# Transformer layer with attention and block-quantised gated feed-forward network

A Trainium2 kernel in raw Bass, and a series of changes to it. Each change is traced through the code, then its result is given.

The kernel is written as phases, each a block in which every engine it uses runs its own instruction stream and semaphore waits order the streams. The projection phase computes queries, keys and values on the tensor engine and splits the first two into three parts stored in DRAM. The attention phase walks 64 heads over three rotating slots of Q, K and V. While one head is scored, exponentiated and multiplied with its values, the row maxima of the next heads are found by units of matmul and reduction, and PSUM tensor ps_t serves in turn the transposed maxima and the transposed outputs. The merge phase copies heads into a two-half buffer, transposes them, applies the output weights and adds the residual; the feed-forward phase quantises its activations in blocks of 16 around two matmul stages.

## The inputs

The reference program's inputs, by name, type and shape:

~~~text
L0_attn_x: float32 [4, 2048, 256]
L0_attn_w_qkv: float32 [768, 256]
L0_attn_w_out: float32 [256, 256]
L0_ffn_w_gate: float32 [704, 256]
L0_ffn_w_up: float32 [704, 256]
L0_ffn_w_down: float32 [256, 704]
~~~

## The kernel

This version passes the check below. Parts that the changes do not touch are left out, as marked.

~~~python
from contextlib import ExitStack
import numpy as np
import concourse.bass as bass
from concourse import mybir
ALU = mybir.AluOpType
ACT = mybir.ActivationFunctionType
AX = mybir.AxisListType
F32 = mybir.dt.float32
BF16 = mybir.dt.bfloat16
I32 = mybir.dt.int32
P = 128
D = 256
I = 704
H = 16
DH = 16
B, S = 4, 2048
KT = S // P
NT = B * KT
KD = D // P
FC = 6
BLK = 16
HW = I // 2
LAST = I - (FC - 1) * P
EPS = 1e-5
EXPONENT = 0x7F800000
ROUNDER = 1.5 * 2.0**22
SHRINK = 1.0 + 2.0**-22
TINY = 1e-12
def blocks_of(ap):
    return ap.rearrange("p (b k) -> p b k", k=BLK)
def spread(scale, width):
    return scale.unsqueeze(2).broadcast_to([P, width // BLK, BLK])
def staged(eng, step, n, back, ahead, unroll=2):
    lo = -(-(back + 2) // unroll) * unroll
    hi = lo + (n - ahead - lo) // unroll * unroll
    for i in range(-ahead, lo):
        step(i, i % unroll, lambda k, i=i: 0 <= i + k < n)
    with eng.Fori(lo, hi - unroll + 1, unroll) as i:
        for u in range(unroll):
            step(i + u, u, lambda k: True)
    for i in range(hi, n + back):
        step(i, i % unroll, lambda k, i=i: 0 <= i + k < n)
class Memory:
    pass
def weights_phase(nc, m, x, w_qkv, w_out, w_gate, w_up, w_down):
    GU = 2 * I // P
    W1, W2 = GU * D, KD * I
    with ExitStack() as ctx:
        def sb(name, shape, dt=F32):
            return ctx.enter_context(nc.sbuf_tensor(name, shape, dt))
        def sem(name):
            return ctx.enter_context(nc.semaphore(name))
        raw = sb("w_raw", [P, W1 + W2])
        gu, dn = raw[:, 0:W1], raw[:, W1:W1 + W2]
        gu3 = gu.rearrange("p (r d) -> p r d", d=D)
        dn3 = dn.rearrange("p (r i) -> p r i", i=I)
        qkv_raw = sb("qkv_raw", [P, 6, D])
        out_raw = sb("out_raw", [P, KD, D])
        scaled = m.va[:, 0:W1 + W2]
        rounder = m.va[:, W1 + W2:2 * (W1 + W2)]
        NB = (W1 + W2) // BLK
        amax, scale, inv = (sb(n, [P, NB]) for n in ("w_amax", "w_scale", "w_inv"))
        ps = ctx.enter_context(nc.psum_tensor("w_ps", [P, 8, 512], F32))
        ffn_loaded, proj_loaded = sem("ffn_w_loaded"), sem("proj_w_loaded")
        x_loaded = [sem(f"x_loaded{b}") for b in range(B)]
        ident_zero, ident_ready = sem("ident_zero"), sem("ident_ready")
        dve_step = sem("w_dve_step")
        quantised = sem("w_quantised")
        turned, kept_a, kept_v = sem("w_turned"), sem("w_kept_act"), sem("w_kept_dve")
        x_stats = sem("x_stats")
        jobs = []
        for k in range(KD):
            for r in range(0, 6, 4):
                n = min(4, 6 - r)
                jobs.append(([qkv_raw[:, r + j, k * P:(k + 1) * P] for j in range(n)],
                             m.w_qkvT[:, k, r * P:(r + n) * P], P))
            jobs.append(([out_raw[:, j, k * P:(k + 1) * P] for j in range(KD)], m.w_outT[:, k, :], P))
        first_quantised = len(jobs)
        for k in range(KD):
            for r in range(0, GU, 4):
                n = min(4, GU - r)
                jobs.append(([gu3[:, r + j, k * P:(k + 1) * P] for j in range(n)],
                             m.w_guT[:, k, r * P:(r + n) * P], P))
        for c in range(FC):
            rows = P if c < FC - 1 else LAST
            jobs.append(([dn3[:, j, c * P:c * P + rows] for j in range(KD)], m.w_dnT[0:rows, c, :], rows))
        with nc.Block() as block:
            @block.sync
            def _(sp):
                half = I - (I // P) * P
                full = I // P
                sp.dma_start(gu3[:, 0:full, :], w_gate[0:full * P, :].rearrange("(r p) d -> p r d", p=P)).then_inc(ffn_loaded, 16)
                sp.dma_start(gu3[0:half, full, :], w_gate[full * P:I, :]).then_inc(ffn_loaded, 16)
                sp.dma_start(gu3[half:P, full, :], w_up[0:half, :]).then_inc(ffn_loaded, 16)
                sp.dma_start(gu3[:, full + 1:GU, :], w_up[half:I, :].rearrange("(r p) d -> p r d", p=P)).then_inc(ffn_loaded, 16)
                sp.dma_start(dn3, w_down.rearrange("(r p) i -> p r i", p=P)).then_inc(ffn_loaded, 16)
                sp.dma_start(qkv_raw[:], w_qkv.rearrange("(r p) d -> p r d", p=P)).then_inc(proj_loaded, 16)
                sp.dma_start(out_raw[:], w_out.rearrange("(r p) d -> p r d", p=P)).then_inc(proj_loaded, 16)
                for b in range(B):
                    sp.dma_start(m.x[:, b * KT:(b + 1) * KT, :], x[b].rearrange("(p k) d -> p k d", k=KT)).then_inc(x_loaded[b], 16)
            @block.gpsimd
            def _(pool):
                nc.gpsimd.memset(m.ident[:], 0.0).then_inc(ident_zero, 1)
                nc.gpsimd.memset(m.ident_bf[:], 0.0).then_inc(ident_zero, 1)
                pool.wait_ge(ident_zero, 2)
                for t in (m.ident, m.ident_bf):
                    nc.gpsimd.affine_select(out=t[:], in_=t[:], compare_op=ALU.not_equal, fill=1.0, base=0,
                                            pattern=[[-1, P]], channel_multiplier=1).then_inc(ident_ready, 1)
            @block.tensor
            def _(pe):
                pe.wait_ge(ident_ready, 2)
                pe.wait_ge(proj_loaded, 32)
                for j, (pieces, _, rows) in enumerate(jobs):
                    if j == first_quantised:
                        pe.wait_ge(quantised, 1)
                    if j >= 8:
                        pe.wait_ge((kept_a, kept_v)[j % 2], (j - 8) // 2 + 1)
                    for k, piece in enumerate(pieces):
                        last = nc.tensor.transpose(ps[0:rows, j % 8, k * P:(k + 1) * P], piece, m.ident[:])
                    last.then_inc(turned, 1)
            @block.scalar
            def _(act):
                for j, (pieces, to, rows) in enumerate(jobs):
                    if j % 2 == 0:
                        act.wait_ge(turned, j + 1)
                        nc.scalar.copy(to, ps[0:rows, j % 8, 0:len(pieces) * P]).then_inc(kept_a, 1)
            @block.vector
            def _(dve):
                n = [0]
                def link(ins):
                    n[0] += 1
                    ins.then_inc(dve_step, 1)
                    dve.wait_ge(dve_step, n[0])
                W = W1 + W2
                dve.wait_ge(ffn_loaded, 80)
                link(nc.vector.tensor_reduce(amax[:], blocks_of(raw[:]), AX.X, ALU.max, apply_absolute_value=True))
                nc.vector.tensor_scalar(scale[:], amax[:], 1.0 / 6.0, TINY, ALU.mult, ALU.max).then_inc(dve_step, 1)
                n[0] += 1
                link(nc.vector.tensor_scalar(inv[:], amax[:], SHRINK / 6.0, TINY, ALU.mult, ALU.max))
                link(nc.vector.reciprocal(inv[:], inv[:]))
                link(nc.vector.tensor_tensor(blocks_of(scaled), blocks_of(raw[:]), spread(inv[:], W), ALU.mult))
                link(nc.vector.tensor_scalar(rounder.bitcast(I32), scaled.bitcast(I32), EXPONENT, None, ALU.bitwise_and))
                link(nc.vector.tensor_scalar(rounder, rounder, 1.0, ROUNDER, ALU.max, ALU.mult))
                link(nc.vector.tensor_tensor(scaled, scaled, rounder, ALU.add))
                link(nc.vector.tensor_tensor(scaled, scaled, rounder, ALU.subtract))
                nc.vector.tensor_tensor(blocks_of(raw[:]), blocks_of(scaled), spread(scale[:], W), ALU.mult).then_inc(quantised, 1)
                for j, (pieces, to, rows) in enumerate(jobs):
                    if j % 2:
                        dve.wait_ge(turned, j + 1)
                        nc.vector.tensor_copy(to, ps[0:rows, j % 8, 0:len(pieces) * P]).then_inc(kept_v, 1)
                for b in range(B):
                    dve.wait_ge(x_loaded[b], 16)
                    with dve.Fori(b * KT, (b + 1) * KT) as t:
                        nc.vector.bn_stats(m.stats[:, t, :], m.x[:, t, :])
def norm_phase(nc, m, tag):
    with ExitStack() as ctx:
        def sb(name):
            return ctx.enter_context(nc.sbuf_tensor(f"{name}_{tag}", [P, NT], F32))
        mean, diff, var, root, corr = (sb(n) for n in ("mean", "diff", "var", "root", "corr"))
        dve_step = ctx.enter_context(nc.semaphore(f"norm_step_{tag}"))
        rooted = ctx.enter_context(nc.semaphore(f"rooted_{tag}"))
        VAR_STEPS = 7
        mean_e, m2_e, mean_o, m2_o = (m.stats[:, :, k] for k in (1, 2, 4, 5))
        with nc.Block() as block:
            @block.vector
            def _(dve):
                n = [0]
                def link(ins):
                    n[0] += 1
                    ins.then_inc(dve_step, 1)
                    dve.wait_ge(dve_step, n[0])
                link(nc.vector.tensor_tensor(mean[:], mean_e, mean_o, ALU.add))
                link(nc.vector.tensor_scalar(mean[:], mean[:], -0.5, None, ALU.mult))
                link(nc.vector.tensor_tensor(diff[:], mean_e, mean_o, ALU.subtract))
                link(nc.vector.tensor_tensor(diff[:], diff[:], diff[:], ALU.mult))
                link(nc.vector.tensor_tensor(var[:], m2_e, m2_o, ALU.add))
                link(nc.vector.scalar_tensor_tensor(out=var[:], in0=diff[:], scalar=D / 4.0, in1=var[:], op0=ALU.mult, op1=ALU.add))
                link(nc.vector.tensor_scalar(var[:], var[:], 1.0 / D, EPS, ALU.mult, ALU.add))
                dve.wait_ge(rooted, 1)
                link(nc.vector.reciprocal(m.rstd[:], root[:]))
                link(nc.vector.tensor_tensor(corr[:], var[:], m.rstd[:], ALU.mult))
                link(nc.vector.tensor_tensor(corr[:], corr[:], m.rstd[:], ALU.mult))
                link(nc.vector.tensor_scalar(corr[:], corr[:], -0.5, 1.5, ALU.mult, ALU.add))
                link(nc.vector.tensor_tensor(m.rstd[:], m.rstd[:], corr[:], ALU.mult))
                link(nc.vector.tensor_tensor(m.shift[:], mean[:], m.rstd[:], ALU.mult))
            @block.scalar
            def _(act):
                act.wait_ge(dve_step, VAR_STEPS)
                nc.scalar.activation(root[:], var[:], ACT.Sqrt).then_inc(rooted, 1)
def ffn_phase(nc, m, tag, out):
    with ExitStack() as ctx:
        def sb(name, shape, dt=F32):
            return ctx.enter_context(nc.sbuf_tensor(f"{name}_{tag}", shape, dt))
        def sem(name):
            return ctx.enter_context(nc.semaphore(f"{name}_{tag}"))
        def bank(name, shape):
            return ctx.enter_context(nc.psum_tensor(f"{name}_{tag}", shape, F32))
        XB, HB = D // BLK, I // BLK
# ... lines 199 to 220 left out
        Z_STEPS = 4
        M_STEPS = 2
        PZ_STEPS = 3
        H_STEPS = 10
        gate = ps_gu[:, 0:2, 0:HW]
        up = ps_gu[:, 2:4, 0:HW]
        def halves(ap):
            return ap.rearrange("p (a i) -> p a i", a=2)
        with nc.Block() as block:
            @block.scalar
            def _(act):
                def step(i, q, live):
                    if live(1):
                        act.wait_ge(zT_turned, i + 2)
                        if live(-1):
                            act.wait_ge(gu_done, i)
                        nc.scalar.copy(zT[:, 1 - q, :], ps_zT[:, 0:KD * P]).then_inc(zT_kept, 1)
                    if live(-2):
                        act.wait_ge(hT_turned, i - 1)
                        if live(-4):
                            act.wait_ge(dn_done, i - 3)
                        nc.scalar.copy(hT[:, q, 0:(FC - 1) * P], ps_hT[:, 0:(FC - 1) * P])
                        nc.scalar.copy(hT[0:LAST, q, (FC - 1) * P:], ps_hT[0:LAST, (FC - 1) * P:FC * P]).then_inc(hT_kept, 1)
                    if live(3):
                        if live(1):
                            act.wait_ge(z_scaled, i + 2)
                        nc.scalar.activation(z[:, 1 - q, :], m.x[:, i + 3, :], ACT.Identity,
                                             bias=m.shift[:, bass.ds(i + 3, 1)], scale=m.rstd[:, bass.ds(i + 3, 1)]).then_inc(z_ready, 1)
                    if live(0):
                        act.wait_ge(gu_done, i + 1)
                        if live(-1):
                            act.wait_ge(h_step, (i - 1) * H_STEPS + 1)
                        nc.scalar.activation(halves(silu[:]), gate, ACT.Silu).then_inc(silu_done, 1)
                staged(act, step, NT, 4, 3)
# ... lines 255 to 259 left out
                        def link(ins):
                            n[0] += 1
                            ins.then_inc(h_step, 1)
                            dve.wait_ge(h_step, i * H_STEPS + n[0])
# ... lines 264 to 302 left out
            @block.gpsimd
            def _(pool):
                def step(i, q, live):
                    if live(0):
                        pool.wait_ge(h_step, (i + 1) * H_STEPS)
                        if live(-2):
                            pool.wait_ge(hT_turned, i - 1)
                        nc.gpsimd.tensor_tensor(blocks_of(hq[:, q, :]), blocks_of(hr[:, q, :]), spread(hscale[:, q, :], I), ALU.mult).then_inc(hq_ready, 1)
                    if live(2):
                        pool.wait_ge(m_step, (i + 3) * M_STEPS)
                        nc.gpsimd.tensor_tensor(zr[:], zs[:, q, :], zM[:], ALU.add).then_inc(pool_z, 1)
                        pool.wait_ge(pool_z, (i + 2) * PZ_STEPS + 1)
                        nc.gpsimd.tensor_tensor(zr[:], zr[:], zM[:], ALU.subtract).then_inc(pool_z, 1)
                        pool.wait_ge(pool_z, (i + 2) * PZ_STEPS + 2)
                        if live(0):
                            pool.wait_ge(zT_turned, i + 1)
                        nc.gpsimd.tensor_tensor(blocks_of(zq[:, q, :]), blocks_of(zr[:]), spread(zscale[:, q, :], D), ALU.mult).then_inc(pool_z, 1)
                    if live(3):
                        pool.wait_ge(z_step, (i + 4) * Z_STEPS)
                        nc.gpsimd.tensor_tensor(blocks_of(zs[:, 1 - q, :]), blocks_of(z[:, 1 - q, :]), spread(zinv[:, 1 - q, :], D), ALU.mult).then_inc(z_scaled, 1)
                staged(pool, step, NT, 4, 3)
            @block.tensor
            def _(pe):
                def step(i, q, live):
# ... lines 327 to 333 left out
                    if live(-2):
# ... lines 335 to 337 left out
                        for c in range(FC):
                            rows = P if c < FC - 1 else LAST
                            last = nc.tensor.transpose(ps_hT[0:rows, c * P:(c + 1) * P], hq[:, q, c * P:c * P + rows], m.ident[:])
                        last.then_inc(hT_turned, 1)
# ... lines 342 to 350 left out
                    if live(-2):
# ... lines 352 to 354 left out
                        for c in range(FC):
                            rows = P if c < FC - 1 else LAST
                            last = nc.tensor.matmul(ps_dn[:, 0:D], hT[0:rows, q, c * P:(c + 1) * P], m.w_dnT[0:rows, c, :],
                                                    start=(c == 0), stop=(c == FC - 1))
                        last.then_inc(dn_done, 1)
                staged(pe, step, NT, 4, 3)
            if out is not None:
                @block.sync
                def _(sp):
                    G = 4
                    result = out.rearrange("b (p k) d -> b p k d", k=KT)
                    with sp.Fori(0, B) as b:
                        for j in range(KT // G):
                            sp.wait_ge(x_done, b * KT + (j + 1) * G)
                            sp.dma_start(result[b, :, j * G:(j + 1) * G, :],
                                         m.x[:, bass.ds(b * KT + j * G, G), :]).then_inc(stored, 16)
                    sp.wait_ge(stored, 16 * NT // G)
def project_phase(nc, m):
    C = 4
    NC = NT // C
    W = C * P
    with ExitStack() as ctx:
        def sb(name, shape, dt=F32):
            return ctx.enter_context(nc.sbuf_tensor(name, shape, dt))
        def sem(name):
            return ctx.enter_context(nc.semaphore(name))
# ... lines 381 to 384 left out
        ps_T = ctx.enter_context(nc.psum_tensor("ps_yT", [P, KD, W], F32))
        ps_qk = ctx.enter_context(nc.psum_tensor("ps_qk", [P, 4, W], F32))
        ps_v = ctx.enter_context(nc.psum_tensor("ps_v", [P, C, D], F32))
        y_ready, y_turned, yT_kept = sem("y_ready"), sem("y_turned"), sem("yT_kept")
        qk_done, v_done, v_kept = sem("qk_done"), sem("v_done"), sem("v_kept")
        high, rested, middle, low = sem("high_part"), sem("rest_ready"), sem("middle_part"), sem("low_part")
        parts_stored = [sem("parts_stored0"), sem("parts_stored1")]
        STORES = 6
        with nc.Block() as block:
            @block.scalar
            def _(act):
                def step(i, q, live):
                    if live(1):
                        act.wait_ge(y_turned, i + 2)
                        if live(-1):
                            act.wait_ge(v_done, i)
                        nc.scalar.copy(yT[:, 1 - q], ps_T[:]).then_inc(yT_kept, 1)
                    if live(2):
                        if live(0):
                            act.wait_ge(y_turned, i + 1)
                        for j in range(C):
                            t = (i + 2) * C + j
                            last = nc.scalar.activation(y[:, q, j, :], m.x[:, t, :], ACT.Identity,
                                                        bias=m.shift[:, bass.ds(t, 1)], scale=m.rstd[:, bass.ds(t, 1)])
                        last.then_inc(y_ready, 1)
                    if live(0):
                        act.wait_ge(qk_done, i + 1)
                        if live(-2):
                            act.wait_ge(parts_stored[q], (i // 2) * (16 * STORES) if isinstance(i, int) else (i - q) * (8 * STORES))
                        nc.scalar.copy(parts[:, q, 0], ps_qk[:]).then_inc(high, 1)
                        act.wait_ge(rested, i + 1)
                        nc.scalar.copy(parts[:, q, 1], rest[:]).then_inc(middle, 1)
                staged(act, step, NC, 2, 2)
            @block.tensor
            def _(pe):
                def step(i, q, live):
                    if live(1):
                        pe.wait_ge(y_ready, i + 2)
                        if live(0):
                            pe.wait_ge(yT_kept, i + 1)
                        for j in range(C):
                            for k in range(KD):
                                last = nc.tensor.transpose(ps_T[:, k, j * P:(j + 1) * P], y[:, 1 - q, j, k * P:(k + 1) * P], m.ident[:])
                        last.then_inc(y_turned, 1)
                    if live(0):
                        pe.wait_ge(yT_kept, i + 1)
                        if live(-1):
                            pe.wait_ge(rested, i)
                        for f in range(4):
                            for k in range(KD):
                                last = nc.tensor.matmul(ps_qk[:, f, :], m.w_qkvT[:, k, f * P:(f + 1) * P], yT[:, q, k, :],
                                                        start=(k == 0), stop=(k == KD - 1))
                        last.then_inc(qk_done, 1)
                        if live(-1):
                            pe.wait_ge(v_kept, i)
                        for j in range(C):
                            for k in range(KD):
                                last = nc.tensor.matmul(ps_v[:, j, :], yT[:, q, k, j * P:(j + 1) * P], m.w_qkvT[:, k, 2 * D:3 * D],
                                                        start=(k == 0), stop=(k == KD - 1))
                        last.then_inc(v_done, 1)
                staged(pe, step, NC, 2, 2)
            @block.vector
            def _(dve):
                v_at = m.va.rearrange("p (b h k d) -> p b k h d", b=B, h=H, d=DH)
                with dve.Fori(0, B) as b:
                    for cc in range(NC // B):
                        dve.wait_ge(high, b * (NC // B) + cc + 1)
                        dve.wait_ge(low, b * (NC // B) + cc)
                        nc.vector.tensor_tensor(rest[:], ps_qk[:], parts[:, cc % 2, 0], ALU.subtract).then_inc(rested, 1)
                        dve.wait_ge(v_done, b * (NC // B) + cc + 1)
                        for j in range(C):
                            last = nc.vector.tensor_copy(v_at[:, b, cc * C + j], ps_v[:, j].rearrange("p (h d) -> p h d", d=DH))
                        last.then_inc(v_kept, 1)
            @block.gpsimd
            def _(pool):
                with pool.Fori(0, NC - 1, 2) as i:
                    for q in range(2):
                        pool.wait_ge(middle, i + q + 1)
                        nc.gpsimd.tensor_tensor(parts[:, q, 2], rest[:], parts[:, q, 1], ALU.subtract).then_inc(low, 1)
            @block.sync
            def _(sp):
                with sp.Fori(0, B) as b:
                    for cc in range(NC // B):
                        sp.wait_ge(low, b * (NC // B) + cc + 1)
                        for s in range(2):
                            for part in range(3):
                                rows = m.qk_parts[s, part].rearrange("(b f p) t -> b p f t", b=B, p=P)
                                sp.dma_start(rows[b, :, :, cc * W:(cc + 1) * W],
                                             parts[:, cc % 2, part, 2 * s:2 * s + 2, :]).then_inc(parts_stored[cc % 2], 16)
                for q in range(2):
                    sp.wait_ge(parts_stored[q], 16 * STORES * NC // 2)
def attend_phase(nc, m):
    NH = B * H
    SLOTS = 3
    PAIRS = 6 * DH
    ROWS = PAIRS + 3
    UNITS = 64
    LEAD = 16
    HALF = S // 2
    with ExitStack() as ctx:
        def sb(name, shape, dt=F32):
            return ctx.enter_context(nc.sbuf_tensor(name, shape, dt))
        def sem(name):
            return ctx.enter_context(nc.semaphore(name))
        Q = [sb(f"Q{s}", [ROWS, S], BF16) for s in range(SLOTS)]
        K = [sb(f"K{s}", [ROWS, S], BF16) for s in range(SLOTS)]
        V = [sb(f"V{s}", [P, KT, 32]) for s in range(SLOTS)]
        probs = sb("probs", [P, 4, HALF])
        OT = sb("OT", [P, 512])
        mx = sb("mx", [P, SLOTS, KT, 4])
        neg, neg_rest = sb("neg_max", [P, KT]), sb("neg_max_rest", [P, KT])
        neg_padded = sb("neg_parts", [P, P], BF16)
        neg_parts = neg_padded[:, 0:3 * KT].rearrange("p (a t) -> p a t", t=KT)
        neg_T = sb("neg_T", [3 * KT, P], BF16)
        denom = sb("inv_sum", [P, 4, 4])
        ps_s = ctx.enter_context(nc.psum_tensor("ps_s", [P, 2, HALF], F32))
        ps_m = ctx.enter_context(nc.psum_tensor("ps_m", [P, 2, 512], F32))
        ps_o = ctx.enter_context(nc.psum_tensor("ps_o", [P, 512], F32))
        ps_t = ctx.enter_context(nc.psum_tensor("ps_t", [P, 512], F32))
        ps_neg = ps_t[:].bitcast(BF16)[:, 0:P]
        qk_loaded = [sem(f"qk_loaded{s}") for s in range(SLOTS)]
        v_ready, ones_set = sem("v_ready"), sem("ones_set")
        unit_done, unit_max = sem("unit_done"), sem("unit_max")
        neg_step, neg_turned, neg_kept, neg_loaded = sem("neg_step"), sem("neg_turned"), sem("neg_kept"), sem("neg_loaded")
        scored, exped, pv_done = sem("scored"), sem("exped"), sem("pv_done")
        o_kept, o_turned, inv_done, o_normed = sem("o_kept"), sem("o_turned"), sem("inv_done"), sem("o_normed")
        LOADS, NEG_STEPS, NEG_LOADS = 6, 5, 3
        def heads(eng, body, tail):
            body(0, 0)
            with eng.Fori(1, NH - 3 - SLOTS + 1, SLOTS) as g:
                for u in range(SLOTS):
                    body(g + u, (1 + u) % SLOTS)
            for g in range(NH - 3, NH):
                body(g, g % SLOTS)
            tail()
        def known(g, at_least):
            return not isinstance(g, int) or g >= at_least
        with nc.Block() as block:
            @block.sync
            def _(sp):
                def load(n, s):
                    for s_, dst, order in ((0, Q[s], ((0, 3, True), (1, 2, True), (2, 1, True))),
                                           (1, K[s], ((0, 3, False), (0, 2, False), (0, 1, False)))):
                        row = 0
                        src = m.qk_parts[s_].rearrange("a (g d) t -> a g d t", d=DH)
                        for part, times, same in order:
                            if same:
                                ap = src[part:part + 1, n].broadcast_to([times, DH, S])
                            else:
                                ap = src[part:part + times, n]
                            to = dst[row:row + times * DH, :]
                            sp.dma_start(to, ap).then_inc(qk_loaded[s], 16)
                            row += times * DH
                def neg_rows(n, s):
                    sp.wait_ge(neg_kept, n + 1)
                    for k in range(3):
                        sp.dma_start(Q[s][PAIRS + k:PAIRS + k + 1, :].rearrange("o (t q) -> o t q", q=P),
                                     neg_T[k * KT:(k + 1) * KT, :]).then_inc(neg_loaded, 16)
                def body(g, s):
                    if not isinstance(g, int) or g + 2 < NH:
                        if known(g, 1):
                            sp.wait_ge(scored, g * 2 * KT)
                            load(g + 2, (s + 2) % SLOTS)
                    if not isinstance(g, int) or g + 1 < NH:
                        neg_rows(g + 1, (s + 1) % SLOTS)
                for n in range(3):
                    load(n, n)
                neg_rows(0, 0)
                heads(sp, body, lambda: None)
            @block.gpsimd
            def _(pool):
                for s in range(SLOTS):
                    nc.gpsimd.memset(V[s][:, :, DH:DH + 1], 1.0)
                    nc.gpsimd.memset(V[s][:, :, DH + 1:], 0.0)
                def keep(n, s):
                    nc.gpsimd.tensor_copy(V[s][:, :, 0:DH], m.va.rearrange("p (g k d) -> p g k d", k=KT, d=DH)[:, n]).then_inc(v_ready, 1)
                for n in range(SLOTS):
                    keep(n, n)
                with pool.Fori(SLOTS, NH - SLOTS, SLOTS) as n:
                    for u in range(SLOTS):
                        pool.wait_ge(pv_done, (n + u - 2) * KT)
                        keep(n + u, u)
                pool.wait_ge(pv_done, (NH - 3) * KT)
                keep(NH - 1, (NH - 1) % SLOTS)
            @block.scalar
            def _(act):
                def keep_o(g):
                    act.wait_ge(pv_done, g * KT)
                    if known(g, 2):
                        act.wait_ge(o_turned, g - 1)
                    nc.scalar.copy(OT[:], ps_o[:]).then_inc(o_kept, 1)
                def body(g, s):
                    for kt in range(KT):
                        for half in range(2):
                            act.wait_ge(scored, g * 2 * KT + 2 * kt + half + 1)
                            if known(g, 1) or kt >= 2:
                                act.wait_ge(pv_done, g * KT + kt - 1)
                            nc.scalar.activation(probs[:, (2 * kt + half) % 4, :], ps_s[:, half, :], ACT.Exp,
                                                 scale=float(DH) ** -0.5).then_inc(exped, 1)
                        if kt == 0 and known(g, 1):
                            keep_o(g)
                heads(act, body, lambda: keep_o(NH))
            @block.vector
            def _(dve):
                def unit(n, s, k):
                    dve.wait_ge(unit_done, n * UNITS + k + 1)
                    nc.vector.tensor_reduce(mx[:, s, k // 4, bass.ds(k % 4, 1)], ps_m[:, k % 2, :], AX.X, ALU.max).then_inc(unit_max, 1)
                def minus_max(n, s):
                    k = [0]
                    def link(ins):
                        k[0] += 1
                        ins.then_inc(neg_step, 1)
                        dve.wait_ge(neg_step, n * NEG_STEPS + k[0])
# ... lines 598 to 610 left out
                def normalise(g):
# ... lines 612 to 616 left out
                    nc.vector.tensor_tensor(to[:, g - 1], o[:, :, :, 0:DH],
                                            denom[:].unsqueeze(3).broadcast_to([P, 4, 4, DH]), ALU.mult).then_inc(o_normed, 1)
                nc.vector.memset(neg_padded[:], 0.0).then_inc(ones_set, 1)
                for s in range(SLOTS):
                    nc.vector.memset(K[s][PAIRS:ROWS, :], 1.0).then_inc(ones_set, 1)
                dve.wait_ge(ones_set, 1 + SLOTS)
                for k in range(UNITS):
                    unit(0, 0, k)
                minus_max(0, 0)
                keep_neg(0)
                for k in range(LEAD):
                    unit(1, 1, k)
                def body(g, s):
                    more, more2 = (not isinstance(g, int) or g + d < NH for d in (1, 2))
                    for kt in range(KT):
                        for j in range(4):
                            k = LEAD + 4 * kt + j
                            if k < UNITS and more:
                                unit(g + 1, (s + 1) % SLOTS, k)
                            if k >= UNITS and more2:
                                unit(g + 2, (s + 2) % SLOTS, k - UNITS)
                        if kt == 4 and known(g, 1):
                            normalise(g)
                        if kt == 11 and more:
                            minus_max(g + 1, (s + 1) % SLOTS)
                        if kt == 12 and more:
                            keep_neg(g + 1)
                heads(dve, body, lambda: normalise(NH))
            @block.tensor
            def _(pe):
                def unit(n, s, k):
                    if k == 0:
                        pe.wait_ge(qk_loaded[s], 16 * LOADS * (n // SLOTS + 1) if isinstance(n, int) else (n - s) * (16 * LOADS // SLOTS) + 16 * LOADS)
                    if known(n, 1) or k >= 2:
                        pe.wait_ge(unit_max, n * UNITS + k - 1)
                    qt, kb = k // 4, k % 4
                    nc.tensor.matmul(ps_m[:, k % 2, :], Q[s][0:PAIRS, qt * P:(qt + 1) * P], K[s][0:PAIRS, kb * 512:(kb + 1) * 512],
                                     start=True, stop=True).then_inc(unit_done, 1)
                def turn_neg(n):
                    pe.wait_ge(neg_step, (n + 1) * NEG_STEPS)
                    if known(n, 2):
                        pe.wait_ge(o_normed, n - 1)
                    nc.tensor.transpose(ps_neg, neg_padded[:], m.ident_bf[:]).then_inc(neg_turned, 1)
                def turn_o(g):
                    pe.wait_ge(o_kept, g)
                    if isinstance(g, int) and g == NH:
                        pe.wait_ge(o_normed, NH - 1)
                    else:
                        pe.wait_ge(neg_kept, g + 1)
                    for j in range(4):
                        last = nc.tensor.transpose(ps_t[:, j * P:(j + 1) * P], OT[:, j * P:(j + 1) * P], m.ident[:])
                    last.then_inc(o_turned, 1)
                def values(g, s, kt):
                    pe.wait_ge(exped, g * 2 * KT + 2 * kt + 2)
                    if kt == 0:
                        pe.wait_ge(v_ready, g + 1)
                        if known(g, 1):
                            pe.wait_ge(o_kept, g)
                    for c in range(4):
                        last = nc.tensor.matmul(ps_o[32 * c:32 * c + 32, :], V[s][:, kt, :],
                                                probs[:, (2 * kt + c // 2) % 4, (c % 2) * 512:(c % 2 + 1) * 512],
                                                start=(kt == 0), stop=(kt == KT - 1))
                    last.then_inc(pv_done, 1)
                def body(g, s):
                    more, more2 = (not isinstance(g, int) or g + d < NH for d in (1, 2))
                    pe.wait_ge(neg_loaded, (g + 1) * 16 * NEG_LOADS)
                    for kt in range(KT):
                        for c in range(4):
                            half = c // 2
                            if c % 2 == 0 and (known(g, 1) or kt >= 1):
                                pe.wait_ge(exped, g * 2 * KT + 2 * kt + half - 1)
                            last = nc.tensor.matmul(ps_s[:, half, (c % 2) * 512:(c % 2 + 1) * 512], K[s][:, kt * P:(kt + 1) * P],
                                                    Q[s][:, c * 512:(c + 1) * 512], start=True, stop=True)
                            if c % 2:
                                last.then_inc(scored, 1)
                            k = LEAD + 4 * kt + c
                            if k < UNITS and more:
                                unit(g + 1, (s + 1) % SLOTS, k)
                            if k >= UNITS and more2:
                                unit(g + 2, (s + 2) % SLOTS, k - UNITS)
                        if kt > 0:
                            values(g, s, kt - 1)
                        elif known(g, 1):
                            values(g - 1, (s + 2) % SLOTS, KT - 1)
                        if kt == 3 and known(g, 1):
                            turn_o(g)
                        if kt == 12 and more:
                            turn_neg(g + 1)
                def tail():
                    values(NH - 1, (NH - 1) % SLOTS, KT - 1)
                    turn_o(NH)
                pe.wait_ge(ones_set, 1 + SLOTS)
                for k in range(UNITS):
                    unit(0, 0, k)
                turn_neg(0)
                for k in range(LEAD):
                    unit(1, 1, k)
                heads(pe, body, tail)
def merge_phase(nc, m):
    G = 4
    NG = NT // G
    with ExitStack() as ctx:
        def sb(name, shape, dt=F32):
            return ctx.enter_context(nc.sbuf_tensor(name, shape, dt))
        def sem(name):
            return ctx.enter_context(nc.semaphore(name))
        a = sb("a", [P, 2, G, H, DH])
        aT = sb("aT", [P, 2, G * KD, P])
        ps_T = ctx.enter_context(nc.psum_tensor("ps_aT", [P, 2, G * KD, P], F32))
        ps_y = ctx.enter_context(nc.psum_tensor("ps_y", [P, 2, G, D], F32))
        a_ready, a_turned, aT_kept = sem("a_ready"), sem("a_turned"), sem("aT_kept")
        y_done, x_done = sem("y_done"), sem("x2_done")
        with nc.Block() as block:
            @block.gpsimd
            def _(pool):
                heads = m.va.rearrange("p (b h k d) -> p b k h d", b=B, h=H, d=DH)
                with pool.Fori(0, B) as b:
                    for j in range(NG // B):
                        i = b * (NG // B) + j
                        for t in range(G):
                            last = nc.gpsimd.tensor_copy(a[:, j % 2, t], heads[:, b, j * G + t])
                        last.then_inc(a_ready, 1)
                        pool.wait_ge(a_turned, i)
            @block.tensor
            def _(pe):
                def step(i, q, live):
                    if live(1):
                        pe.wait_ge(a_ready, i + 2)
                        if live(-1):
                            pe.wait_ge(aT_kept, i)
                        for t in range(G):
                            flat = a[:, 1 - q, t].rearrange("p h d -> p (h d)")
                            for k in range(KD):
                                last = nc.tensor.transpose(ps_T[:, 1 - q, t * KD + k, :], flat[:, k * P:(k + 1) * P], m.ident[:])
                        last.then_inc(a_turned, 1)
                    if live(0):
                        pe.wait_ge(aT_kept, i + 1)
                        if live(-2):
                            pe.wait_ge(x_done, i - 1)
                        for t in range(G):
                            for k in range(KD):
                                last = nc.tensor.matmul(ps_y[:, q, t, :], aT[:, q, t * KD + k, :], m.w_outT[:, k, :],
                                                        start=(k == 0), stop=(k == KD - 1))
                        last.then_inc(y_done, 1)
                staged(pe, step, NG, 2, 1)
            @block.scalar
            def _(act):
                def step(i, q, live):
                    if live(0):
                        act.wait_ge(a_turned, i + 1)
                        if live(-2):
                            act.wait_ge(y_done, i - 1)
                        nc.scalar.copy(aT[:, q], ps_T[:, q]).then_inc(aT_kept, 1)
                staged(act, step, NG, 2, 0)
            @block.vector
            def _(dve):
                def step(i, q, live):
                    if live(0):
                        dve.wait_ge(y_done, i + 1)
                        tiles = m.x[:, bass.ds(i * G, G), :]
                        nc.vector.tensor_tensor(tiles, ps_y[:, q], tiles, ALU.add).then_inc(x_done, 1)
                        dve.wait_ge(x_done, i + 1)
                        for t in range(G):
                            nc.vector.bn_stats(m.stats[:, i * G + t, :], m.x[:, i * G + t, :])
                staged(dve, step, NG, 2, 0)
def program(nc, x, w_qkv, w_out, w_gate, w_up, w_down, out, qk_parts):
    with ExitStack() as ctx:
        def sb(name, shape, dt=F32):
            return ctx.enter_context(nc.sbuf_tensor(name, shape, dt))
# ... lines 786 to 806 left out
INS = ["L0_attn_x", "L0_attn_w_qkv", "L0_attn_w_out", "L0_ffn_w_gate", "L0_ffn_w_up", "L0_ffn_w_down"]
def kernel(**inputs):
    import concourse.bacc as bacc
    from concourse.bass_utils import run_bass_kernel_spmd
    nc = bacc.Bacc("TRN2", target_bir_lowering=False, num_devices=1)
    arrays, args = {}, []
    for name in INS:
        a = np.ascontiguousarray(inputs[name])
        arrays[f"in_{name}"] = a
        args.append(nc.dram_tensor(f"in_{name}", a.shape, mybir.dt.from_np(a.dtype), kind="ExternalInput").ap())
    out = nc.dram_tensor("out", (B, S, D), F32, kind="ExternalOutput").ap()
    qk_parts = nc.dram_tensor("qk_parts_dram", (2, 3, B * H * DH, S), BF16, kind="Internal").ap()
# ... lines 819 to 822 left out
~~~

## The check

Each version is built for the chip and then run in the instruction-level simulator with its race detector on. The run must end, and the outputs must be finite and agree with the reference within bounds. A version can fail by a data race (a PSUM bank conflict among them), a semaphore race, a deadlock, NaN or inf, wrong values, a read of memory that it has not written, or a refusal by the build. The simulator fills memory that was never written with NaN and refuses most reads of bytes that still belong to an earlier tile.

## Change 1, to the kernel above

~~~diff
--- before.py
+++ after.py
@@ -705,7 +705,7 @@
                 def tail():
                     values(NH - 1, (NH - 1) % SLOTS, KT - 1)
                     turn_o(NH)
-                pe.wait_ge(ones_set, 1 + SLOTS)
+                pe.wait_ge(ones_set, SLOTS)
                 for k in range(UNITS):
                     unit(0, 0, k)
                 turn_neg(0)
~~~

The tensor engine's wait on ones_set before its first unit in attend_phase is lowered from 1 + SLOTS to SLOTS. Two things are to be checked: whether the memset of K[2][PAIRS:ROWS, :] is ordered before the first score matmul that reads those rows, and whether the memset of neg_padded is ordered before the transpose in turn_neg(0).

`PAIRS = 6 * DH` is 96 and `ROWS = PAIRS + 3` is 99, so each K[s] memset fills rows 96 to 98. The vector engine raises ones_set four times, once for neg_padded and once for each K[s], so a count of 3 does not by itself cover K[2]. Right after its wait the tensor engine runs units 0 and 1 of head 0, which read only `K[s][0:PAIRS, kb * 512:(kb + 1) * 512]` and the same rows of Q, rows 0 to 95. Unit 2 waits for unit_max to reach 1, and every unit_max increment stands behind the vector engine's own `dve.wait_ge(ones_set, 1 + SLOTS)`, which needs all four memsets. Rows 96 to 98 of K[2] are first read in body(2, 2), far behind that wait, so their memset is ordered.

turn_neg(0) follows the 64 units of head 0, and unit 63 waits for unit_max 62. turn_neg also waits for neg_step 5, raised by the links of minus_max(0, 0), which is called after the vector engine's wait for four. The memset of neg_padded is therefore complete before the transpose.

Verdict: it passes the check.

Result: the version passed the check.

## Change 2, to the kernel above

~~~diff
--- before.py
+++ after.py
@@ -40,6 +40,10 @@
             step(i + u, u, lambda k: True)
     for i in range(hi, n + back):
         step(i, i % unroll, lambda k, i=i: 0 <= i + k < n)
+def batches(eng, body):
+    body(0)
+    with eng.Fori(1, B) as b:
+        body(b)
 class Memory:
     pass
 def weights_phase(nc, m, x, w_qkv, w_out, w_gate, w_up, w_down):
@@ -446,15 +450,17 @@
             @block.vector
             def _(dve):
                 v_at = m.va.rearrange("p (b h k d) -> p b k h d", b=B, h=H, d=DH)
-                with dve.Fori(0, B) as b:
+                def body(b):
                     for cc in range(NC // B):
                         dve.wait_ge(high, b * (NC // B) + cc + 1)
-                        dve.wait_ge(low, b * (NC // B) + cc)
+                        if not isinstance(b, int) or cc >= 1:
+                            dve.wait_ge(low, b * (NC // B) + cc)
                         nc.vector.tensor_tensor(rest[:], ps_qk[:], parts[:, cc % 2, 0], ALU.subtract).then_inc(rested, 1)
                         dve.wait_ge(v_done, b * (NC // B) + cc + 1)
                         for j in range(C):
                             last = nc.vector.tensor_copy(v_at[:, b, cc * C + j], ps_v[:, j].rearrange("p (h d) -> p h d", d=DH))
                         last.then_inc(v_kept, 1)
+                batches(dve, body)
             @block.gpsimd
             def _(pool):
                 with pool.Fori(0, NC - 1, 2) as i:
@@ -510,11 +516,12 @@
         o_kept, o_turned, inv_done, o_normed = sem("o_kept"), sem("o_turned"), sem("inv_done"), sem("o_normed")
         LOADS, NEG_STEPS, NEG_LOADS = 6, 5, 3
         def heads(eng, body, tail):
-            body(0, 0)
-            with eng.Fori(1, NH - 3 - SLOTS + 1, SLOTS) as g:
+            for g in range(2):
+                body(g, g)
+            with eng.Fori(2, NH - 2 - SLOTS + 1, SLOTS) as g:
                 for u in range(SLOTS):
-                    body(g + u, (1 + u) % SLOTS)
-            for g in range(NH - 3, NH):
+                    body(g + u, (2 + u) % SLOTS)
+            for g in range(NH - 2, NH):
                 body(g, g % SLOTS)
             tail()
         def known(g, at_least):
@@ -730,13 +737,15 @@
             @block.gpsimd
             def _(pool):
                 heads = m.va.rearrange("p (b h k d) -> p b k h d", b=B, h=H, d=DH)
-                with pool.Fori(0, B) as b:
+                def body(b):
                     for j in range(NG // B):
                         i = b * (NG // B) + j
+                        if not isinstance(b, int) or j >= 2:
+                            pool.wait_ge(a_turned, i - 1)
                         for t in range(G):
                             last = nc.gpsimd.tensor_copy(a[:, j % 2, t], heads[:, b, j * G + t])
                         last.then_inc(a_ready, 1)
-                        pool.wait_ge(a_turned, i)
+                batches(pool, body)
             @block.tensor
             def _(pe):
                 def step(i, q, live):
~~~

The first batch is peeled from two loops through a new batches helper, heads now loops from head 2, and merge_phase's a_turned wait moves ahead of the copies with target i - 1. Two things are to be checked: whether that wait protects each half of a until its transposes have read it, and whether heads gives every head once, with slot g % SLOTS.

NG is 16 and `NG // B` is 4, so j % 2 equals i % 2 and group i overwrites the half that group i - 2 filled. The tensor engine raises a_turned once per group, on the last of 8 transposes. The Trainium skill (TensorE: Matmul & The Clock Gate) states that matmuls, of which a transpose is one, complete in program order, so a count of i - 1 covers groups 0 to i - 2. The wait is skipped only for i = 0 and 1, each the first group to fill its half. Group i - 2 is transposed once a_ready reaches i - 1, raised by copies ahead of the wait, so the wait can be met.

NH is 64, so the loop runs g = 2, 5, ..., 59 and covers heads 2 to 61; heads 0, 1, 62 and 63 stand outside it, 64 in all. Each g leaves remainder 2 modulo 3, so `(2 + u) % SLOTS` is the head's slot. Head 61 reaches ahead to 63, still below NH. In the peeled vector batch only a wait for low to reach 0 disappears.

Verdict: it passes the check.

Result: the version passed the check.

## Change 3, to the kernel above

~~~diff
--- before.py
+++ after.py
@@ -659,9 +659,7 @@
                     nc.tensor.transpose(ps_neg, neg_padded[:], m.ident_bf[:]).then_inc(neg_turned, 1)
                 def turn_o(g):
                     pe.wait_ge(o_kept, g)
-                    if isinstance(g, int) and g == NH:
-                        pe.wait_ge(o_normed, NH - 1)
-                    else:
+                    if not (isinstance(g, int) and g == NH):
                         pe.wait_ge(neg_kept, g + 1)
                     for j in range(4):
                         last = nc.tensor.transpose(ps_t[:, j * P:(j + 1) * P], OT[:, j * P:(j + 1) * P], m.ident[:])
~~~

In turn_o, the wait for o_normed to reach NH - 1 in the final call is removed, while the other calls keep their wait on neg_kept. Two things are to be checked: whether OT holds the last head's output before turn_o(NH) transposes it, and whether normalise(NH - 1) has finished reading ps_t before turn_o(NH) writes it.

The value matmuls raise pv_done 16 times per head, so the last head brings it to 1024. The scalar engine's tail calls keep_o(64), which waits for that count, copies ps_o to OT and brings o_kept to 64. turn_o(64) still has `pe.wait_ge(o_kept, g)`, so OT holds the last head.

ps_t has 512 fp32 values per partition, 2 KiB, one bank. normalise(63) runs at kt == 4 of the vector engine's body(63), and turn_o(64) writes the same bank. The highest o_normed count awaited on the tensor engine is now 62, in turn_neg(63). turn_o(63) waits for neg_kept 64, but its `keep_neg(g + 1)` is called in the vector engine's body(62), ahead of normalise(63). body(63) issues no units and no turn_neg. The remaining chain, pv_done to keep_o(64) to o_kept, passes only through the tensor and scalar engines.

Nothing therefore orders the read of ps_t in normalise(63) before the transposes of turn_o(64). The Trainium skill (PSUM — Partial Sum Buffer) states that the hardware does not arbitrate two engines on one bank and quadrant, so this is a data race.

Verdict: it fails with a data race.

Result: the version failed with a data race.

~~~text
PsumBankConflict: PSUM bank conflict (core 0): PE WRITE(ps_t) and the earlier DVE READ(ps_t) both use PSUM bank 7, partitions 0-31, and nothing orders them: the earlier instruction is DVE instruction #5951 and engine PE is only synchronized with DVE instructions through #5949. Two engines may not access one 2048-byte PSUM bank within the same 32-partition quadrant at the same time, reads included and whether or not their bytes overlap (here partitions 0-127 on DVE and 0-127 on PE): the bank is one single-ported RAM per partition and the hardware does not arbitrate. On trn2 the NEFF runs to completion and NRT reports TRAINIUM_NC_ERROR_TYPE_PSUM_COLLISION (NRT_EXEC_COMPLETED_WITH_ERR, code 1004), a colliding read can return corrupted data and a colliding Activation or DVE write is mostly dropped; measured for every pairing of a PE write, an Activation read or write and a DVE read or write in one block, clean across quadrants and across banks. Order the two with a semaphore wait, or put them on different banks. (neuron-cc's scheduler fences such pairs, in a pass concourse does not run; Tile serializes the accesses to each PSUM bank.)
[cut]
~~~
